# Respreading the attention phase's pipeline: split layer norms, shifted transposes, loads and mask rows, and job banks derived from the schedule

A Trainium2 kernel in raw Bass, reviewed for correctness before it was run.

## The reference

~~~python
import numpy as np
import jax
import jax.numpy as jnp
def _softmax(x, axis=-1):
    return jax.nn.softmax(x, axis=axis)
def _gelu(x):
    return jax.nn.gelu(x, approximate=True)
def _silu(x):
    return jax.nn.silu(x)
def _sigmoid(x):
    return jax.nn.sigmoid(x)
def _layernorm(x, axis=-1, eps=1e-05):
    m = jnp.mean(x, axis=axis, keepdims=True)
    v = jnp.var(x, axis=axis, keepdims=True)
    return (x - m) / jnp.sqrt(v + eps)
def _scatter_add(tgt, idx, src, axis=0):
    return tgt.at[idx].add(src)
def _segment_sum(src, seg, n):
    return jax.ops.segment_sum(src, seg, n)
kernel_name = 'mk_flamingo_gated_d1_seqx_r4_a04bdc'
def setup_inputs(seed: int=0):
    np.random.seed(seed)
    _w = jnp.asarray
    def _rec_inputs():
        import jax
        import jax.numpy as jnp
        _rk = jax.random.key(seed)
        x = -0.0002928 + 1 * jax.random.normal(jax.random.fold_in(_rk, 1), (16, 512, 256), jnp.float32)
        _lenS = 512 - jax.random.randint(jax.random.fold_in(_rk, 7), (16,), 0, max(1, 512 // 4) + 1, jnp.int32)
        _lenS2 = 1601 - jax.random.randint(jax.random.fold_in(_rk, 8), (16,), 0, max(1, 1601 // 4) + 1, jnp.int32)
        _ctx_1024P = jax.random.normal(jax.random.fold_in(_rk, 11), (16, 16, 256), jnp.float32)
        _ctx_1024c = jax.random.dirichlet(jax.random.fold_in(_rk, 511), 0.3 * jnp.ones((16,), jnp.float32), (16, 1601))
        _ctx_1024t = jnp.einsum('bsk,bkd->bsd', _ctx_1024c, _ctx_1024P)
        _ctx_1024t = _ctx_1024t * jax.lax.rsqrt(jnp.mean(jnp.square(_ctx_1024t)) + 1e-12) * 0.953939
        ctx_1024 = -0.000292821 + 1.00034 * (_ctx_1024t + 0.3 * jax.random.normal(jax.random.fold_in(_rk, 611), (16, 1601, 256), jnp.float32))
        _g = jax.random.normal(jax.random.fold_in(_rk, 9001), (2, 1), jnp.float32)
        _g = jnp.sign(_g) * jnp.maximum(jnp.abs(_g), 1.0) + (_g == 0) * 1.0
        g_xattn = _g[0]
        g_ffn = _g[1]
        return (x, ctx_1024, g_xattn, g_ffn)
    x, ctx_1024, g_xattn, g_ffn = _rec_inputs()
    def _L0_xattn_setup():
        import jax, jax.numpy as jnp
        import numpy as np
        HIDDEN = 256
        HEADS = 16
        HEAD_DIM = HIDDEN // HEADS
        SCALE = 1.0 / np.sqrt(HEAD_DIM).astype(np.float32)
        key = jax.random.key(seed)
        ks = jax.random.split(key, 8)
        b, t = (2, 512)
        x = jax.random.normal(ks[0], (b, t, HIDDEN), dtype=jnp.float32)
        context = x
        s = 0.02
        Wq = jax.random.normal(ks[1], (HIDDEN, HIDDEN), dtype=jnp.float32) * s
        Wk = jax.random.normal(ks[2], (HIDDEN, HIDDEN), dtype=jnp.float32) * s
        Wv = jax.random.normal(ks[3], (HIDDEN, HIDDEN), dtype=jnp.float32) * s
        Wo = jax.random.normal(ks[4], (HIDDEN, HIDDEN), dtype=jnp.float32) * s
        bo = jnp.zeros((HIDDEN,), dtype=jnp.float32)
        return {'x': x, 'context': context, 'Wq': Wq, 'Wk': Wk, 'Wv': Wv, 'Wo': Wo, 'bo': bo}
    _L0_xattn_all = _L0_xattn_setup()
    _L0_xattn_in = {k: v for k, v in _L0_xattn_all.items() if k in ('Wq', 'Wk', 'Wv', 'Wo', 'bo')}
    del _L0_xattn_all
    def _L0_ffn_setup():
        import jax, jax.numpy as jnp
        import numpy as np
        CAPACITY = 2
        B, S, D, E, I = (4, 1024, 256, 8, 1024)
        key = jax.random.key(seed)
        k0, k1, k2, k3, k4 = jax.random.split(key, 5)
        x = jax.random.normal(k0, (B, S, D), dtype=jnp.float32)
        gate_w = jax.random.normal(k1, (E, D), dtype=jnp.float32) * 0.006
        w_gate = jax.random.normal(k2, (E, I, D), dtype=jnp.float32) * (1.0 / np.sqrt(D))
        w_up = jax.random.normal(k3, (E, I, D), dtype=jnp.float32) * (1.0 / np.sqrt(D))
        w_down = jax.random.normal(k4, (E, D, I), dtype=jnp.float32) * (1.0 / np.sqrt(I))
        return {'x': x, 'gate_w': gate_w, 'w_gate': w_gate, 'w_up': w_up, 'w_down': w_down}
    _L0_ffn_all = _L0_ffn_setup()
    _L0_ffn_in = {k: v for k, v in _L0_ffn_all.items() if k in ('gate_w', 'w_gate', 'w_up', 'w_down')}
    del _L0_ffn_all
    return {'x': x, 'ctx_1024': ctx_1024, 'g_xattn': g_xattn, 'g_ffn': g_ffn, 'L0_xattn_Wq': _L0_xattn_in['Wq'], 'L0_xattn_Wk': _L0_xattn_in['Wk'], 'L0_xattn_Wv': _L0_xattn_in['Wv'], 'L0_xattn_Wo': _L0_xattn_in['Wo'], 'L0_xattn_bo': _L0_xattn_in['bo'], 'L0_ffn_gate_w': _L0_ffn_in['gate_w'], 'L0_ffn_w_gate': _L0_ffn_in['w_gate'], 'L0_ffn_w_up': _L0_ffn_in['w_up'], 'L0_ffn_w_down': _L0_ffn_in['w_down']}
def reference(x, ctx_1024, g_xattn, g_ffn, L0_xattn_Wq, L0_xattn_Wk, L0_xattn_Wv, L0_xattn_Wo, L0_xattn_bo, L0_ffn_gate_w, L0_ffn_w_gate, L0_ffn_w_up, L0_ffn_w_down):
    import jax
    import jax.numpy as jnp
    def _L0_xattn_ref(x, context, Wq, Wk, Wv, Wo, bo):
        import jax, jax.numpy as jnp
        import numpy as np
        HIDDEN = 256
        HEADS = 16
        HEAD_DIM = HIDDEN // HEADS
        SCALE = 1.0 / np.sqrt(HEAD_DIM).astype(np.float32)
        b, t, c = x.shape
        kv_t = context.shape[1]
        q = x @ Wq.T
        k = context @ Wk.T
        v = context @ Wv.T
        q = q.reshape(b, t, HEADS, HEAD_DIM).transpose(0, 2, 1, 3)
        k = k.reshape(b, kv_t, HEADS, HEAD_DIM).transpose(0, 2, 1, 3)
        v = v.reshape(b, kv_t, HEADS, HEAD_DIM).transpose(0, 2, 1, 3)
        scores = jnp.einsum('bhqd,bhkd->bhqk', q, k) * SCALE
        causal = jnp.tril(jnp.ones((t, kv_t), dtype=bool))
        scores = jnp.where(causal[None, None, :, :], scores, -jnp.inf)
        probs = jax.nn.softmax(scores, axis=-1)
        y = jnp.einsum('bhqk,bhkd->bhqd', probs, v)
        y = y.transpose(0, 2, 1, 3).reshape(b, t, c)
        return y @ Wo.T + bo
    def _L0_ffn_ref(x, gate_w, w_gate, w_up, w_down):
        import jax, jax.numpy as jnp
        import numpy as np
        CAPACITY = 2
        B, S, D = x.shape
        E = gate_w.shape[0]
        k = S // E * CAPACITY
        logits = jnp.einsum('bsd,ed->bse', x, gate_w)
        affinity = jax.nn.softmax(logits, axis=-1)
        affinity = jnp.transpose(affinity, (0, 2, 1))
        gating, idx = jax.lax.top_k(affinity, k)
        bidx = jnp.arange(B)[:, None, None]
        x_in = x[bidx, idx]
        h = jax.nn.silu(jnp.einsum('bekd,eid->beki', x_in, w_gate)) * jnp.einsum('bekd,eid->beki', x_in, w_up)
        x_e = jnp.einsum('beki,edi->bekd', h, w_down)
        out = jnp.zeros_like(x).at[bidx, idx].add(gating[..., None] * x_e)
        return out
    x = x + jnp.tanh(g_xattn[0]) * _L0_xattn_ref(_layernorm(x, axis=-1), ctx_1024, L0_xattn_Wq, L0_xattn_Wk, L0_xattn_Wv, L0_xattn_Wo, L0_xattn_bo)
    x = x + jnp.tanh(g_ffn[0]) * _L0_ffn_ref(_layernorm(x, axis=-1), L0_ffn_gate_w, L0_ffn_w_gate, L0_ffn_w_up, L0_ffn_w_down)
    return x
_drawn_inputs = setup_inputs
def setup_inputs(seed=0):
    import zlib
    import numpy as np
    out = dict(_drawn_inputs(seed))
    spreads = {'L0_xattn_bo': (0.0, 0.1)}
    factors = {'L0_xattn_Wq': 8.0, 'L0_xattn_Wk': 8.0}
    for name, (base, spread) in spreads.items():
        noise = np.random.default_rng([zlib.crc32(name.encode()), seed]).standard_normal(out[name].shape)
        drawn = base * np.exp(spread * noise) if base else spread * noise
        out[name] = jnp.asarray(drawn.astype(out[name].dtype))
    for name, factor in factors.items():
        out[name] = (out[name] * factor).astype(out[name].dtype)
    return out
~~~

## The kernel before

This version passed the check below.

Parts that the change does not touch are left out, as marked.

~~~python
from contextlib import ExitStack
import concourse.bass as bass
from concourse import mybir
ALU = mybir.AluOpType
ACT = mybir.ActivationFunctionType
AX = mybir.AxisListType
F32 = mybir.dt.float32
BF16 = mybir.dt.bfloat16
U32 = mybir.dt.uint32
P = 128
BATCH = 16
T = 512
D = 256
HEADS = 16
HD = D // HEADS
NT = T // P
NH2 = D // P
GROUPS = 4
GH = HEADS // GROUPS
EXPERTS = 8
SLOTS = T // EXPERTS * 2
INNER = 1024
EPS = 1e-5
NEG = -1e30
PRODUCTS = [(c, rw, rs) for c in range(NH2) for rw, rs in ((0, 0), (0, 1), (1, 0))]
STACK = 6 * HD
ROWS = STACK + 2
MAX_UNITS = [(0, 0, 4), (1, 0, 2), (1, 2, 2)] + [(i, h, 1) for i in (2, 3) for h in range(GH)]
NMAX = len(MAX_UNITS)
SC_UNITS = []
for _h in (0, 2):
    SC_UNITS += [(_h, 1, (0,)), (_h, 1, (1, 3)), (_h + 1, 1, (0,)), (_h + 1, 1, (1, 3)), (_h, 2, (2,))]
NSC = len(SC_UNITS)
SC_BANK = [0, 1, 2, 0, 1, 2, 0, 1, 2, 1]
SC_BEFORE = [6 - NSC, 9 - NSC, 8 - NSC, 0, 1, 2, 3, 4, 5, 7]
PWIDTH = [T - P * j for j in range(NT)]
POFF = [0, 512, 1024, 896]
PALL = sum(PWIDTH)
def steps(body, jobs_only=False):
    b = body
    order = []
    extra = {
        0: {0: [("ln1", b + 1)], 1: [("mt", b - 1, 3), ("mt+", b - 1, 3), ("yt", b - 1, 0)],
            2: [("yt+", b - 1, 0), ("yb", b - 2, 1)],
            3: [("yb+", b - 2, 1), ("ln1+", b + 1)], 4: [("mrow", b - 1, 3), ("o", b - 2, 0), ("o+", b - 2, 0)],
            5: [("o", b - 2, 1), ("o+", b - 2, 1)],
            6: [("tx", b + 1, 0), ("tx+", b + 1, 0)], 7: [("tx", b + 1, 1), ("tx+", b + 1, 1)],
            8: [("tc", b + 1, 0), ("tc+", b + 1, 0)], 9: [("tc", b + 1, 1), ("tc+", b + 1, 1)]},
        1: {0: [("stack", b, 2)], 1: [("mt", b, 0), ("mt+", b, 0), ("yt", b - 1, 1)], 2: [("yt+", b - 1, 1)],
            3: [("ln2", b - 2)], 4: [("q", b + 1, 0), ("q+", b + 1, 0)], 6: [("q", b + 1, 1), ("q+", b + 1, 1)],
            7: [("mrow", b, 0)], 8: [("ln2+", b - 2)]},
        2: {0: [("stack", b, 3), ("qstore", b + 1), ("xs", b - 2)],
            1: [("mt", b, 1), ("mt+", b, 1), ("yt", b - 1, 2)], 2: [("yt+", b - 1, 2)],
            3: [("yb", b - 1, 0), ("yb+", b - 1, 0)], 4: [("k", b + 1, 0), ("k+", b + 1, 0)],
            6: [("k", b + 1, 1), ("k+", b + 1, 1)], 7: [("mrow", b, 1)],
            8: [("xt", b - 2, 0), ("xt+", b - 2, 0), ("res", b - 1)],
            9: [("xt", b - 2, 1), ("xt+", b - 2, 1), ("vaug", b)]},
        3: {0: [("kstore", b + 1)], 1: [("mt", b, 2), ("mt+", b, 2), ("yt", b - 1, 3), ("load", b + 2)],
            2: [("yt+", b - 1, 3)], 3: [("ll", b - 2), ("ll+", b - 2)],
            4: [("v", b + 1, 0), ("v+", b + 1, 0)], 5: [("lt", b - 2), ("lt+", b - 2)],
            6: [("v", b + 1, 1), ("v+", b + 1, 1), ("stack", b + 1, 0)], 7: [("mrow", b, 2)],
            8: [("save", b - 2)], 10: [("stack", b + 1, 1)]},
    }
    for g in range(GROUPS):
        sc = (b, g - 2) if g >= 2 else (b - 1, g + 2)
        pv = (b, g - 3) if g >= 3 else (b - 1, g + 1)
        for k in range(NMAX):
            order.append(("max", b, g, k))
            if k < NSC:
                order.append(("sc", *sc, k))
            if k in (1, 3, 5, 7):
                order.append(("pv", *pv, k // 2))
            if k == 8:
                order.append(("pv+", *pv))
            order += extra[g].get(k, [])
    return [p for p in order if not isinstance(p[1], int) or 0 <= p[1] < BATCH]
JOB_ORDER = [("mt", 3), ("yt", 0), ("yb", 1), ("o", 0), ("o", 1), ("tx", 0), ("tx", 1), ("tc", 0), ("tc", 1),
             ("mt", 0), ("yt", 1), ("q", 0), ("q", 1),
             ("mt", 1), ("yt", 2), ("yb", 0), ("k", 0), ("k", 1), ("xt", 0), ("xt", 1),
             ("mt", 2), ("yt", 3), ("ll", 0), ("v", 0), ("lt", 0), ("v", 1)]
JOB_BANK = {job: i % 2 for i, job in enumerate(JOB_ORDER)}
JOBS_A_BATCH = {"yt": 4, "yb": 2, "o": 2, "tx": 2, "tc": 2, "mt": 4, "q": 2, "k": 2, "xt": 2, "ll": 1, "lt": 1, "v": 2}
def key(p):
    return (p[0], p[2] if len(p) > 2 else 0)
def count(b, per, k):
    return b * per + k
def wait(eng, s, value):
    if not isinstance(value, int) or value > 0:
        eng.wait_ge(s, value)
def wait_apart(eng, s, value, passed):
    wait(eng, s, value)
    if not isinstance(value, int):
        eng.sem_inc(passed, 1)
def flamingo(nc, x, ctx_kv, g_xattn, g_ffn, wq, wk, wv, wo, bo, gate_w, w_gate, w_up, w_down, out):
    with ExitStack() as stack:
        def sem(name):
            return stack.enter_context(nc.semaphore(name))
        def sb(ctx, name, shape, dt):
            return ctx.enter_context(nc.sbuf_tensor(name, shape, dt))
        bank = [stack.enter_context(nc.psum_tensor(f"bank{i}", [P, 512], F32)) for i in range(8)]
        max_bank, sc_bank, pv_bank, job_bank = bank[0:2], bank[2:5], bank[5], bank[6:8]
        q_dram = nc.dram_tensor("q_parts", [BATCH, GROUPS, 3, HD * GH, T], BF16, kind="Internal").ap()
        k_dram = nc.dram_tensor("k_parts", [BATCH, GROUPS, 3, HD * GH, T], BF16, kind="Internal").ap()
        m_dram = nc.dram_tensor("m_parts", [BATCH, GROUPS, 2, GH * NT, P], BF16, kind="Internal").ap()
        tok_dram = nc.dram_tensor("tokens", [BATCH * T, 2 * D], BF16, kind="Internal").ap()
        ident = sb(stack, "ident", [P, P], F32)
        identb = sb(stack, "identb", [P, P], BF16)
        aff = sb(stack, "aff", [P, NT, EXPERTS * BATCH], F32)
        tanh_g = sb(stack, "tanh_g", [P, 2], F32)
        passed = {n: sem(f"passed_{n}") for n in ("dve", "pool", "sp")}
        with ExitStack() as ctx:
            attention(nc, ctx, stack, sb, sem, locals())
        with ExitStack() as ctx:
            experts(nc, ctx, sb, sem, locals())
def attention(nc, ctx, stack, sb, sem, g):
# ... lines 116 to 125 left out
    minus_half = sb(ctx, "minus_half", [P, NT], F32)
    x_t = sb(ctx, "x_t", [P, NT, D], F32)
    ctx_t = sb(ctx, "ctx_t", [P, NT, D], F32)
    res_t = sb(ctx, "res_t", [P, NT, D], F32)
    xn = sb(ctx, "xn", [P, NT, D], F32)
    xT = sb(ctx, "xT", [P, 2, NH2, T], BF16)
    cT = sb(ctx, "cT", [P, 2, NH2, T], BF16)
# ... lines 133 to 144 left out
    ynT = sb(ctx, "ynT", [P, 2, NH2, T], BF16)
    x1 = sb(ctx, "x1", [P, NT, D], F32)
    xn2 = sb(ctx, "xn2", [P, NT, D], F32)
    tok = sb(ctx, "tok", [P, NT, 2 * D], BF16)
    xn2T = sb(ctx, "xn2T", [P, NH2, T], F32)
    stats = {n: sb(ctx, f"{n}_stats", [P, NT, 6], F32) for n in ("ln1", "ln2")}
    mean_var = {n: sb(ctx, f"{n}_mv", [P, NT, 2], F32) for n in ("ln1", "ln2")}
    var_eps = {n: sb(ctx, f"{n}_ve", [P, NT], F32) for n in ("ln1", "ln2")}
    rstd = {n: sb(ctx, f"{n}_rstd", [P, NT], F32) for n in ("ln1", "ln2")}
    lmax = sb(ctx, "lmax", [P, NT, 1], F32)
    logit = sb(ctx, "logit", [P, NT, EXPERTS], F32)
# ... lines 156 to 158 left out
    with ExitStack() as tmp:
# ... lines 160 to 163 left out
        loaded, gates_loaded, consts, cast, turned, hi_taken, evac, tanh_done, bias_done = (
            sem(n) for n in ("loaded", "gates_loaded", "consts", "cast", "turned", "hi_taken", "evac", "tanh_done", "bias_done"))
        order = [(n, o) for n in ("wq", "wk", "wv", "wo") for o in range(NH2)]
        def turned_weights(name, o, i, r, src_bank):
            dst, src = wT[name][:, r, i, o * P:(o + 1) * P], src_bank[:, i * P:(i + 1) * P]
            if name in ("wq", "wk"):
                dst = dst.rearrange("p (g d h) -> p g h d", g=2, h=GH)
                src = src.rearrange("p (g h d) -> p g h d", g=2, h=GH)
            return dst, src
        with nc.Block() as block:
            @block.sync
# ... lines 175 to 197 left out
            def _(dve):
                nc.vector.memset(ks[STACK:ROWS, :, :, :], 1.0).then_inc(cast, 1)
                dve.wait_ge(consts, 9)
                nc.vector.tensor_copy(identb[:, :], ident[:, :]).then_inc(cast, 1)
                for n, (name, o) in enumerate(order):
                    dve.wait_ge(hi_taken, n + 1)
                    for i in range(NH2):
                        dst, src = turned_weights(name, o, i, 1, job_bank[n % 2])
                        hi, _ = turned_weights(name, o, i, 0, job_bank[n % 2])
                        last = nc.vector.tensor_tensor(dst, src, hi, ALU.subtract)
                    last.then_inc(evac, 1)
                dve.wait_ge(gates_loaded, 48)
# ... lines 210 to 212 left out
            def _(pe):
                pe.wait_ge(loaded, 80)
                pe.wait_ge(consts, 9)
                for n, (name, o) in enumerate(order):
                    if n >= 2:
                        pe.wait_ge(evac, n - 1)
# ... lines 219 to 221 left out
                    last.then_inc(turned, 1)
                n = len(order)
                pe.wait_ge(evac, n - 1)
                for i in range(NH2):
# ... lines 226 to 262 left out
    lmax_done, lexp_done, lsum_done, lrec_done, aff_done = (
        sem(n) for n in ("lmax_done", "lexp_done", "lsum_done", "lrec_done", "aff_done"))
    def rounds(eng, body):
        for b in (-1, 0, 1, 2):
            for p in steps(b):
# ... lines 268 to 274 left out
    def free_bank(pe, b, p):
# ... lines 276 to 280 left out
        else:
# ... lines 282 to 284 left out
            q = q[-1]
        wait(pe, read[q[0]], count(q[1], JOBS_A_BATCH[q[0]], key(q)[1] + 1))
    with nc.Block() as block:
        @block.sync
        def _(sp):
            def hold(s, value):
                wait_apart(sp, s, value, passed["sp"])
            def load(b):
                hold(ln_done["ln1"], count(b, NT, 0))
                sp.dma_start(x_t[:, :, :], x[b].rearrange("(i p) d -> p i d", p=P)).then_inc(x_loaded, 16)
                hold(filled["tc"], count(b, NH2, 0))
                sp.dma_start(ctx_t[:, :, :], ctx_kv[b][0:T, :].rearrange("(i p) d -> p i d", p=P)).then_inc(ctx_loaded, 16)
            def piece(body, p):
                kind, b = p[0], p[1]
                if kind == "load":
# ... lines 300 to 334 left out
                elif kind == "save":
                    hold(ln_stats["ln2"], count(b, NT, NT))
                    sp.dma_start(out[b].rearrange("(i p) d -> p i d", p=P), x1[:, :, :]).then_inc(x1_stored, 16)
                    hold(tok_lo, count(b, 1, 1))
                    if isinstance(b, int):
                        dst = tok_dram[b * T:(b + 1) * T, :]
                    else:
                        dst = tok_dram[bass.ts(b, T), :]
                    sp.dma_start(dst.rearrange("(i p) d -> p i d", p=P), tok[:, :, :]).then_inc(tok_stored, 16)
            load(0)
            rounds(sp, piece)
            sp.wait_ge(x1_stored, 16 * BATCH)
            sp.wait_ge(tok_stored, 16 * BATCH)
        @block.tensor
        def _(pe):
            def piece(body, p):
                kind, b = p[0], p[1]
                if key(p) in JOB_BANK:
# ... lines 353 to 369 left out
                elif kind == "sc":
# ... lines 371 to 376 left out
                    for h in range(nh):
                        for j in tiles:
                            dst = sc_bank[SC_BANK[k]]
                            nc.tensor.matmul(dst[:, at:at + PWIDTH[j]], ks[:, gr, h0 + h, j * P:(j + 1) * P],
                                             qs[:, gr, h0 + h, j * P:T], start=True, stop=False)
                            last = nc.tensor.matmul(dst[:, at:at + P], identb[:, :], mask_kq[:, :],
                                                    start=False, stop=True)
                            at += PWIDTH[j]
                    last.then_inc(sc_filled, 1)
                elif kind == "pv":
# ... lines 387 to 396 left out
                    if j == NT - 1:
                        last.then_inc(pv_filled, 1)
                elif kind == "mt":
                    gr = p[2]
                    wait(pe, max_read, count(b, GROUPS * NMAX, (gr + 1) * NMAX))
                    nc.tensor.transpose(to[0:GH * NT, 0:P], mx[:, gr % 2, :, :].rearrange("p h i -> p (h i)"),
                                        ident[:, :]).then_inc(filled[kind], 1)
                elif kind == "yt":
                    wait(pe, pv_read, count(b, GROUPS, p[2] + 1))
                    for i in range(NT):
                        last = nc.tensor.transpose(to[:, i * P:(i + 1) * P], yT[:, i * P:(i + 1) * P], ident[:, :])
                    last.then_inc(filled[kind], 1)
                elif kind in ("yb", "tx", "tc", "xt"):
                    half = p[2]
                    src = {"yb": yq, "tx": xn, "tc": ctx_t, "xt": xn2}[kind]
                    if kind == "yb":
                        wait(pe, read["yt"], count(b, GROUPS, 2 * half + 2))
                    elif kind == "tx":
                        wait(pe, ln_done["ln1"], count(b, NT, NT))
                    elif kind == "tc":
                        wait(pe, ctx_loaded, count(b, 16, 16))
                    else:
                        wait(pe, ln_done["ln2"], count(b, NT, NT))
                    for i in range(NT):
                        last = nc.tensor.transpose(to[:, i * P:(i + 1) * P], src[:, i, half * P:(half + 1) * P],
                                                   ident[:, :])
                    last.then_inc(filled[kind], 1)
                elif kind in ("q", "k"):
                    t = p[2]
                    src, made = (xT, "tx") if kind == "q" else (cT, "tc")
                    wait(pe, read[made], count(b, 2, 2))
                    for n, (c, rw, rs) in enumerate(PRODUCTS):
                        last = nc.tensor.matmul(to[:, :], wT["w" + kind][:, rw, c, t * P:(t + 1) * P],
                                                src[:, rs, c, :], start=(n == 0), stop=(n == len(PRODUCTS) - 1))
                    last.then_inc(filled[kind], 1)
                elif kind in ("v", "o"):
                    src, made = (cT, "tc") if kind == "v" else (ynT, "yb")
                    wait(pe, read[made], count(b, 2, 2))
                    for i2 in range(2):
                        i = 2 * p[2] + i2
                        for n, (c, rw, rs) in enumerate(PRODUCTS):
                            last = nc.tensor.matmul(to[:, i2 * D:(i2 + 1) * D], src[:, rs, c, i * P:(i + 1) * P],
                                                    wT["w" + kind][:, rw, c, :], start=(n == 0),
                                                    stop=(n == len(PRODUCTS) - 1))
                    last.then_inc(filled[kind], 1)
                elif kind == "ll":
                    wait(pe, read["xt"], count(b, 2, 2))
                    for c in range(NH2):
                        for i in range(NT):
# ... lines 446 to 448 left out
                    last.then_inc(filled[kind], 1)
                elif kind == "lt":
                    wait(pe, read["ll"], count(b, 1, 1))
                    nc.tensor.transpose(to[:, 0:P], llT[:, :], ident[:, :]).then_inc(filled[kind], 1)
            rounds(pe, piece)
        @block.scalar
        def _(act):
            def piece(body, p):
                kind, b = p[0], p[1]
                job = kind[:-1] if kind.endswith("+") else None
                if job and (job, key(p)[1]) in JOB_BANK:
                    src = job_bank[JOB_BANK[(job, key(p)[1])]]
                if kind == "sc":
                    gr, k = p[2], p[3]
# ... lines 463 to 471 left out
                elif kind == "pv+":
                    n = count(b, GROUPS, p[2])
                    wait(act, pv_filled, n + 1)
                    wait(act, filled["yt"], n)
                    nc.scalar.activation(yT[:, :], pv_bank[:, :], ACT.Copy).then_inc(pv_read, 1)
                elif kind == "mt+":
                    n = count(b, GROUPS, p[2])
                    wait(act, filled["mt"], n + 1)
                    wait(act, mrow_stored, n * 16)
                    nc.scalar.activation(m_parts[:, 0, :], src[0:GH * NT, 0:P], ACT.Copy, scale=-1.0)\
                        .then_inc(hi_done["mt"], 1)
                elif kind in ("tx+", "tc+", "yb+", "xt+"):
                    half = p[2]
                    dst, user, per = {"tx": (xT, "q", 2), "tc": (cT, "v", 2), "yb": (ynT, "o", 2),
                                      "xt": (xn2T, "ll", 1)}[job]
                    wait(act, filled[job], count(b, 2, half + 1))
                    wait(act, filled[user], count(b, per, 0))
                    if job == "xt":
                        nc.scalar.activation(dst[:, half, :], src[:, :], ACT.Copy).then_inc(read[job], 1)
                    else:
                        nc.scalar.activation(dst[:, 0, half, :], src[:, :], ACT.Copy).then_inc(hi_done[job], 1)
                elif kind in ("q+", "k+"):
                    t = p[2]
                    wait(act, filled[job], count(b, 2, t + 1))
                    wait(act, stored[job], count(b, 96, 0))
                    nc.scalar.activation(parts[job][:, 0, t, :], src[:, :], ACT.Copy).then_inc(hi_done[job], 1)
                elif kind == "v+":
                    wait(act, filled["v"], count(b, 2, p[2] + 1))
                    wait(act, vaug_done, count(b, 1, 0))
                    nc.scalar.activation(v_new[:, 2 * p[2]:2 * p[2] + 2, :],
                                         src[:, :].rearrange("p (i d) -> p i d", i=2), ACT.Copy).then_inc(read["v"], 1)
                elif kind == "ll+":
                    wait(act, filled["ll"], count(b, 1, 1))
                    wait(act, filled["lt"], count(b, 1, 0))
                    nc.scalar.activation(llT[:, :], src[:, 0:P], ACT.Copy).then_inc(read["ll"], 1)
                elif kind == "lt+":
                    wait(act, read["lt"], count(b, 1, 1))
                    wait(act, aff_done, count(b, 1, 0))
                    nc.scalar.activation(lexp[:, :, :], logit[:, :, :], ACT.Exp).then_inc(lexp_done, 1)
            rounds(act, piece)
        @block.vector
        def _(dve):
            def norm_stats(n, src, b):
                for i in range(NT):
                    nc.vector.bn_stats(stats[n][:, i, :], src[:, i, :]).then_inc(ln_stats[n], 1)
                wait_apart(dve, ln_stats[n], count(b, NT, NT), passed["dve"])
                for i in range(NT):
                    nc.vector.bn_aggr(mean_var[n][:, i, :], stats[n][:, i, :]).then_inc(ln_aggr[n], 1)
                wait(dve, ln_aggr[n], count(b, NT, NT))
                wait(dve, ln_rstd[n], count(b, 1, 0))
                nc.vector.tensor_scalar_add(var_eps[n][:, :], mean_var[n][:, :, 1], EPS).then_inc(ln_var[n], 1)
            def norm_apply(n, dst, src, b):
                wait(dve, ln_rstd[n], count(b, 1, 1))
                for i in range(NT):
                    nc.vector.tensor_scalar(dst[:, i, :], src[:, i, :], mean_var[n][:, i, 0:1],
                                            rstd[n][:, i:i + 1], ALU.subtract, ALU.mult).then_inc(ln_done[n], 1)
            def piece(body, p):
                kind, b = p[0], p[1]
                job = kind[:-1] if kind.endswith("+") else None
                if job and (job, key(p)[1]) in JOB_BANK:
                    src = job_bank[JOB_BANK[(job, key(p)[1])]]
                if kind == "max":
                    gr, k = p[2], p[3]
                    i, h0, nh = MAX_UNITS[k]
                    w = P * (i + 1)
                    if k == 0:
                        wait(dve, filled["mt"], count(b, GROUPS, gr - 1))
                    wait(dve, max_filled, count(b, GROUPS * NMAX, gr * NMAX + k + 1))
                    nc.vector.tensor_reduce(mx[:, gr % 2, h0:h0 + nh, i], max_bank[(gr * NMAX + k) % 2][
                        :, 0:nh * w].rearrange("p (h w) -> p h w", h=nh), AX.X, ALU.max).then_inc(max_read, 1)
                elif kind == "mt+":
                    wait(dve, hi_done["mt"], count(b, GROUPS, p[2] + 1))
                    nc.vector.scalar_tensor_tensor(m_parts[:, 1, :], src[0:GH * NT, 0:P], -1.0, m_parts[:, 0, :],
                                                   ALU.mult, ALU.subtract).then_inc(read["mt"], 1)
                elif kind in ("tx+", "tc+", "yb+"):
                    half = p[2]
                    dst = {"tx": xT, "tc": cT, "yb": ynT}[job]
                    wait(dve, hi_done[job], count(b, 2, half + 1))
                    nc.vector.tensor_tensor(dst[:, 1, half, :], src[:, :], dst[:, 0, half, :], ALU.subtract)\
                        .then_inc(read[job], 1)
                elif kind in ("q+", "k+"):
                    t = p[2]
                    n = count(b, 4, t + (2 if job == "k" else 0))
                    wait(dve, hi_done[job], count(b, 2, t + 1))
                    wait(dve, rest_split, n - 1)
                    nc.vector.tensor_tensor(rest[:, t, :], src[:, :], parts[job][:, 0, t, :], ALU.subtract)\
                        .then_inc(read[job], 1)
                elif kind == "yt+":
                    gr = p[2]
                    n = count(b, GROUPS, gr + 1)
                    wait(dve, filled["yt"], n)
                    view = src[:, :].rearrange("p (i h c) -> p i h c", i=NT, h=GH)
                    nc.vector.reciprocal(rden[:, :, :, :], view[:, :, :, HD:HD + 1]).then_inc(rden_done, 1)
                    wait(dve, rden_done, n)
                    wait(dve, filled["yb"], count(b, 2, gr // 2 - 1))
                    nc.vector.tensor_tensor(
                        yq[:, :, gr * GH * HD:(gr + 1) * GH * HD].rearrange("p i (h d) -> p i h d", h=GH),
                        view[:, :, :, 0:HD], rden[:, :, :, :].broadcast_to([P, NT, GH, HD]), ALU.mult)\
                        .then_inc(read["yt"], 1)
                elif kind == "o+":
                    t = p[2]
                    wait(dve, filled["o"], count(b, 2, t + 1))
                    wait(dve, res_done, count(b, 1, 1))
                    if t == 0:
                        wait(dve, x1_stored, count(b, 16, 0))
                        wait(dve, ln_done["ln2"], count(b, NT, 0))
                    nc.vector.scalar_tensor_tensor(
                        x1[:, 2 * t:2 * t + 2, :], src[:, :].rearrange("p (i d) -> p i d", i=2), tanh_g[:, 0:1],
                        res_t[:, 2 * t:2 * t + 2, :], ALU.mult, ALU.add).then_inc(read["o"], 1)
                elif kind == "ln1":
                    wait(dve, x_loaded, count(b, 16, 16))
                    norm_stats("ln1", x_t, b)
                elif kind == "ln1+":
                    wait(dve, filled["tx"], count(b, 2, 0))
                    norm_apply("ln1", xn, x_t, b)
                elif kind == "ln2":
                    wait(dve, read["o"], count(b, 2, 2))
                    norm_stats("ln2", x1, b)
                elif kind == "ln2+":
                    wait(dve, filled["xt"], count(b, 2, 0))
                    wait(dve, tok_lo, count(b, 1, 0))
                    norm_apply("ln2", xn2, x1, b)
                elif kind == "vaug":
                    wait(dve, pv_filled, count(b, GROUPS, 0))
                    wait(dve, read["v"], count(b, 2, 2))
                    nc.vector.tensor_copy(v_aug[:, :, :, 0:HD],
                                          v_new[:, :, :].rearrange("p i (h d) -> p i h d", h=HEADS))\
                        .then_inc(vaug_done, 1)
                elif kind == "lt+":
                    wait(dve, filled["lt"], count(b, 1, 1))
                    view = src[:, 0:P].rearrange("p (i e) -> p i e", i=NT)[:, :, 0:EXPERTS]
                    nc.vector.tensor_reduce(lmax[:, :, 0], view, AX.X, ALU.max).then_inc(lmax_done, 1)
                    wait(dve, lmax_done, count(b, 1, 1))
                    wait(dve, lexp_done, count(b, 1, 0))
                    nc.vector.tensor_tensor(logit[:, :, :], view, lmax[:, :, :].broadcast_to([P, NT, EXPERTS]),
                                            ALU.subtract).then_inc(read["lt"], 1)
                    wait(dve, lexp_done, count(b, 1, 1))
                    nc.vector.tensor_reduce(lsum[:, :, 0], lexp[:, :, :], AX.X, ALU.add).then_inc(lsum_done, 1)
                    wait(dve, lsum_done, count(b, 1, 1))
                    nc.vector.reciprocal(lrec[:, :, :], lsum[:, :, :]).then_inc(lrec_done, 1)
                    wait(dve, lrec_done, count(b, 1, 1))
                    dst = aff[:, :, :].rearrange("p i (e b) -> p i e b", b=BATCH)
                    dst = dst[:, :, :, b:b + 1] if isinstance(b, int) else dst[:, :, :, bass.ds(b, 1)]
                    nc.vector.tensor_tensor(dst.rearrange("p i e o -> p i (e o)"), lexp[:, :, :],
                                            lrec[:, :, :].broadcast_to([P, NT, EXPERTS]),
                                            ALU.mult).then_inc(aff_done, 1)
            rounds(dve, piece)
        @block.gpsimd
        def _(pool):
            def piece(body, p):
                kind, b = p[0], p[1]
                if kind in ("ln1", "ln2"):
                    wait(pool, ln_var[kind], count(b, 1, 1))
                    wait(pool, ln_done[kind], count(b, NT, 0))
                    nc.gpsimd.tensor_tensor(out=rstd[kind][:, :], in0=var_eps[kind][:, :], in1=minus_half[:, :],
                                            op=ALU.pow).then_inc(ln_rstd[kind], 1)
                elif kind in ("q+", "k+"):
                    job, t = kind[0], p[2]
                    wait_apart(pool, read[job], count(b, 2, t + 1), passed["pool"])
                    nc.gpsimd.tensor_copy(parts[job][:, 1, t, :], rest[:, t, :]).then_inc(part_mid, 1)
                    wait(pool, part_mid, count(b, 4, t + (2 if job == "k" else 0) + 1))
                    nc.gpsimd.tensor_tensor(out=parts[job][:, 2, t, :], in0=rest[:, t, :],
                                            in1=parts[job][:, 1, t, :], op=ALU.subtract).then_inc(rest_split, 1)
                elif kind == "res":
                    wait(pool, res_loaded, count(b, 16, 16))
                    nc.gpsimd.tensor_tensor(out=res_t[:, :, :], in0=res_t[:, :, :],
                                            in1=bias[:, :].unsqueeze(1).broadcast_to([P, NT, D]),
                                            op=ALU.add).then_inc(res_done, 1)
                elif kind == "xs":
                    wait(pool, ln_done["ln2"], count(b, NT, NT))
                    wait_apart(pool, tok_stored, count(b, 16, 0), passed["pool"])
                    nc.gpsimd.tensor_copy(tok[:, :, 0:D], xn2[:, :, :]).then_inc(tok_hi, 1)
                    wait(pool, tok_hi, count(b, 1, 1))
                    nc.gpsimd.tensor_tensor(out=tok[:, :, D:2 * D], in0=xn2[:, :, :], in1=tok[:, :, 0:D],
                                            op=ALU.subtract).then_inc(tok_lo, 1)
            part_mid = sem("part_mid")
            rounds(pool, piece)
def experts(nc, ctx, sb, sem, g):
    ident, identb, aff, tanh_g, passed = g["ident"], g["identb"], g["aff"], g["tanh_g"], g["passed"]
# ... lines 651 to 653 left out
    CHUNK = BATCH // 4
    CHUNKS = BATCH // CHUNK
    IT = INNER // P
    WJOBS = 12
    ROUNDS = SLOTS // 8
# ... lines 659 to 661 left out
    top_atf = sb(ctx, "top_atf", [P, SLOTS], F32)
    batch_base = sb(ctx, "batch_base", [P, EXPERTS * BATCH], F32)
    row_of = sb(ctx, "row_of", [P, EXPERTS * BATCH], U32)
    gating = sb(ctx, "gating", [P, EXPERTS * BATCH], F32)
    row_now = sb(ctx, "row_now", [P, 2, BATCH], U32)
    gate_now = sb(ctx, "gate_now", [P, 2, BATCH], F32)
    w_raw = {"gate": sb(ctx, "gate_raw", [P, IT, D], F32), "up": sb(ctx, "up_raw", [P, IT, D], F32),
             "down": sb(ctx, "down_raw", [P, NH2, INNER], F32)}
# ... lines 670 to 681 left out
    S = {n: sem(n) for n in names}
# ... lines 683 to 685 left out
    PARTS = ("gate", "up", "down")
    def schedule(pair):
        order = []
        for par in range(2):
            e = pair * 2 + par
            for c in range(CHUNKS):
                nxt = (e, par, c + 1) if c + 1 < CHUNKS else (e + 1, 1 - par, 0)
                aft = (e, par, c + 2) if c + 2 < CHUNKS else (e + 1, 1 - par, c + 2 - CHUNKS)
                last = (e, par, c - 1) if c else (e - 1, 1 - par, CHUNKS - 1)
                if c == 1:
                    order.append(("columns", e + 1, 1 - par, 0))
                order += [("gather", *aft, s) for s in range(CHUNK)]
                for it in range(IT):
                    order.append(("up", e, par, c, it))
                    if it in (0, 2, 4, 6):
                        order.append(("tok", *nxt, it // 2))
                    if it in (1, 3, 5):
                        order.append(("weights", e + 1, 1 - par, 0, 3 * c + it // 2))
                    if it == 7 and c in (1, 2, 3):
                        order.append(("load", e + 2, par, 0, PARTS[c - 1]))
                order += [("down", *last, s) for s in range(CHUNK)]
        return [p for p in order if not isinstance(p[1], int) or 0 <= p[1] < EXPERTS]
    def run(eng, piece, first, final):
        for p in first:
# ... lines 710 to 719 left out
    BEFORE = ([("load", 0, 0, 0, n) for n in PARTS] + [("weights", 0, 0, 0, k) for k in range(WJOBS)]
              + [("load", 1, 1, 0, n) for n in PARTS] + [("columns", 0, 0, 0)]
              + [("gather", 0, 0, c, s) for c in range(2) for s in range(CHUNK)]
              + [("tok", 0, 0, 0, s) for s in range(CHUNK)])
    AFTER = [("down", EXPERTS - 1, 1, CHUNKS - 1, s) for s in range(CHUNK)]
    def is_first(e):
        return isinstance(e, int) and e == 0
    def weights_bank(e, k):
        return tok_bank if is_first(e) and k % 2 else w_bank
    def weights_dst(par, r, k):
        part, q = PARTS[k // 4], k % 4
        if part == "down":
            return w_out[:, par, r, 2 * q:2 * q + 2, :].rearrange("p i d -> p (i d)")
        return w_in[part][:, par, r, q // 2, (q % 2) * 512:(q % 2 + 1) * 512]
    with nc.Block() as block:
        @block.sync
        def _(sp):
            src = {"gate": g["w_gate"], "up": g["w_up"], "down": g["w_down"]}
            def piece(p):
                if p[0] == "load":
                    _, e, _, _, n = p
                    wait(sp, S["w_turned"], (e - 1) * WJOBS + 4 * (PARTS.index(n) + 1))
# ... lines 742 to 745 left out
        def _(pool):
            nc.gpsimd.iota(batch_base[:, :], pattern=[[0, EXPERTS], [T, BATCH]], base=0, channel_multiplier=0,
                           allow_small_or_imprecise_dtypes=True).then_inc(S["base_made"], 1)
            def piece(p):
                kind, e, par, c = p[:4]
                n = e * CHUNKS + c
                if kind == "weights" and is_first(e):
                    k = p[4]
                    wait(pool, S["w_copied"], k + 1)
# ... lines 755 to 943 left out
INPUTS = ["x", "ctx_1024", "g_xattn", "g_ffn", "L0_xattn_Wq", "L0_xattn_Wk", "L0_xattn_Wv", "L0_xattn_Wo",
          "L0_xattn_bo", "L0_ffn_gate_w", "L0_ffn_w_gate", "L0_ffn_w_up", "L0_ffn_w_down"]
def kernel(**inputs):
# ... lines 947 to 951 left out
    for name in INPUTS:
        a = np.ascontiguousarray(inputs[name])
        arrays[f"in_{name}"] = a
        args.append(nc.dram_tensor(f"in_{name}", a.shape, mybir.dt.from_np(a.dtype), kind="ExternalInput").ap())
    args.append(nc.dram_tensor("out_0", (BATCH, T, D), F32, kind="ExternalOutput").ap())
# ... lines 957 to 960 left out
~~~

## The change

The change evens out the work between the row-maximum reductions in the attention rounds. Each layer norm's statistics and apply steps become two half pieces. `ln1` statistics run one round ahead, and the `tc` transposes, the `load` and the `mrow` stores move to emptier or earlier steps. The PSUM bank of each job is now computed from `steps(BATCH // 2)` instead of a hand-kept `JOB_ORDER`, so the schedule has one source.

~~~diff
--- before.py
+++ after.py
@@ -35,32 +35,33 @@
 SC_BEFORE = [6 - NSC, 9 - NSC, 8 - NSC, 0, 1, 2, 3, 4, 5, 7]
 PWIDTH = [T - P * j for j in range(NT)]
 POFF = [0, 512, 1024, 896]
 PALL = sum(PWIDTH)
-def steps(body, jobs_only=False):
+def steps(body):
     b = body
-    order = []
+    order = [("ln1", 0, 0), ("ln1", 0, 1)] if isinstance(b, int) and b == -1 else []
     extra = {
-        0: {0: [("ln1", b + 1)], 1: [("mt", b - 1, 3), ("mt+", b - 1, 3), ("yt", b - 1, 0)],
-            2: [("yt+", b - 1, 0), ("yb", b - 2, 1)],
-            3: [("yb+", b - 2, 1), ("ln1+", b + 1)], 4: [("mrow", b - 1, 3), ("o", b - 2, 0), ("o+", b - 2, 0)],
+        0: {0: [("ln1+", b + 1, 0)], 1: [("mt", b - 1, 3), ("mt+", b - 1, 3), ("yt", b - 1, 0)],
+            2: [("mrow", b - 1, 3), ("yt+", b - 1, 0), ("yb", b - 2, 1)], 3: [("yb+", b - 2, 1)],
+            4: [("o", b - 2, 0), ("o+", b - 2, 0), ("ln1+", b + 1, 1)],
             5: [("o", b - 2, 1), ("o+", b - 2, 1)],
-            6: [("tx", b + 1, 0), ("tx+", b + 1, 0)], 7: [("tx", b + 1, 1), ("tx+", b + 1, 1)],
-            8: [("tc", b + 1, 0), ("tc+", b + 1, 0)], 9: [("tc", b + 1, 1), ("tc+", b + 1, 1)]},
-        1: {0: [("stack", b, 2)], 1: [("mt", b, 0), ("mt+", b, 0), ("yt", b - 1, 1)], 2: [("yt+", b - 1, 1)],
-            3: [("ln2", b - 2)], 4: [("q", b + 1, 0), ("q+", b + 1, 0)], 6: [("q", b + 1, 1), ("q+", b + 1, 1)],
-            7: [("mrow", b, 0)], 8: [("ln2+", b - 2)]},
-        2: {0: [("stack", b, 3), ("qstore", b + 1), ("xs", b - 2)],
-            1: [("mt", b, 1), ("mt+", b, 1), ("yt", b - 1, 2)], 2: [("yt+", b - 1, 2)],
+            7: [("tx", b + 1, 0), ("tx+", b + 1, 0)], 9: [("tx", b + 1, 1), ("tx+", b + 1, 1)]},
+        1: {0: [("stack", b, 2)], 1: [("mt", b, 0), ("mt+", b, 0), ("yt", b - 1, 1)],
+            2: [("mrow", b, 0), ("yt+", b - 1, 1)],
+            3: [("ln2", b - 2, 0)], 4: [("q", b + 1, 0), ("q+", b + 1, 0)], 5: [("ln2", b - 2, 1)],
+            6: [("q", b + 1, 1), ("q+", b + 1, 1)], 7: [("tc", b + 1, 0), ("tc+", b + 1, 0)],
+            8: [("ln2+", b - 2, 0)], 9: [("ln2+", b - 2, 1)]},
+        2: {0: [("stack", b, 3), ("qstore", b + 1), ("xs", b - 2), ("tc", b + 1, 1), ("tc+", b + 1, 1)],
+            1: [("mt", b, 1), ("mt+", b, 1), ("yt", b - 1, 2)], 2: [("mrow", b, 1), ("yt+", b - 1, 2)],
             3: [("yb", b - 1, 0), ("yb+", b - 1, 0)], 4: [("k", b + 1, 0), ("k+", b + 1, 0)],
-            6: [("k", b + 1, 1), ("k+", b + 1, 1)], 7: [("mrow", b, 1)],
+            5: [("load", b + 2)], 6: [("k", b + 1, 1), ("k+", b + 1, 1)],
             8: [("xt", b - 2, 0), ("xt+", b - 2, 0), ("res", b - 1)],
             9: [("xt", b - 2, 1), ("xt+", b - 2, 1), ("vaug", b)]},
-        3: {0: [("kstore", b + 1)], 1: [("mt", b, 2), ("mt+", b, 2), ("yt", b - 1, 3), ("load", b + 2)],
-            2: [("yt+", b - 1, 3)], 3: [("ll", b - 2), ("ll+", b - 2)],
+        3: {0: [("kstore", b + 1)], 1: [("mt", b, 2), ("mt+", b, 2), ("yt", b - 1, 3)],
+            2: [("mrow", b, 2), ("yt+", b - 1, 3)], 3: [("ll", b - 2), ("ll+", b - 2)],
             4: [("v", b + 1, 0), ("v+", b + 1, 0)], 5: [("lt", b - 2), ("lt+", b - 2)],
-            6: [("v", b + 1, 1), ("v+", b + 1, 1), ("stack", b + 1, 0)], 7: [("mrow", b, 2)],
-            8: [("save", b - 2)], 10: [("stack", b + 1, 1)]},
+            6: [("v", b + 1, 1), ("v+", b + 1, 1), ("stack", b + 1, 0)], 7: [("ln1", b + 2, 0)],
+            8: [("save", b - 2)], 9: [("ln1", b + 2, 1)], 10: [("stack", b + 1, 1)]},
     }
     for g in range(GROUPS):
         sc = (b, g - 2) if g >= 2 else (b - 1, g + 2)
         pv = (b, g - 3) if g >= 3 else (b - 1, g + 1)
@@ -73,16 +74,12 @@
             if k == 8:
                 order.append(("pv+", *pv))
             order += extra[g].get(k, [])
     return [p for p in order if not isinstance(p[1], int) or 0 <= p[1] < BATCH]
-JOB_ORDER = [("mt", 3), ("yt", 0), ("yb", 1), ("o", 0), ("o", 1), ("tx", 0), ("tx", 1), ("tc", 0), ("tc", 1),
-             ("mt", 0), ("yt", 1), ("q", 0), ("q", 1),
-             ("mt", 1), ("yt", 2), ("yb", 0), ("k", 0), ("k", 1), ("xt", 0), ("xt", 1),
-             ("mt", 2), ("yt", 3), ("ll", 0), ("v", 0), ("lt", 0), ("v", 1)]
-JOB_BANK = {job: i % 2 for i, job in enumerate(JOB_ORDER)}
-JOBS_A_BATCH = {"yt": 4, "yb": 2, "o": 2, "tx": 2, "tc": 2, "mt": 4, "q": 2, "k": 2, "xt": 2, "ll": 1, "lt": 1, "v": 2}
 def key(p):
     return (p[0], p[2] if len(p) > 2 else 0)
+JOBS_A_BATCH = {"yt": 4, "yb": 2, "o": 2, "tx": 2, "tc": 2, "mt": 4, "q": 2, "k": 2, "xt": 2, "ll": 1, "lt": 1, "v": 2}
+JOB_BANK = {job: i % 2 for i, job in enumerate(key(p) for p in steps(BATCH // 2) if p[0] in JOBS_A_BATCH)}
 def count(b, per, k):
     return b * per + k
 def wait(eng, s, value):
     if not isinstance(value, int) or value > 0:
@@ -510,20 +507,22 @@
                     nc.scalar.activation(lexp[:, :, :], logit[:, :, :], ACT.Exp).then_inc(lexp_done, 1)
             rounds(act, piece)
         @block.vector
         def _(dve):
-            def norm_stats(n, src, b):
-                for i in range(NT):
+            def norm_stats(n, src, b, half):
+                for i in (2 * half, 2 * half + 1):
                     nc.vector.bn_stats(stats[n][:, i, :], src[:, i, :]).then_inc(ln_stats[n], 1)
+                if half == 0:
+                    return
                 wait_apart(dve, ln_stats[n], count(b, NT, NT), passed["dve"])
                 for i in range(NT):
                     nc.vector.bn_aggr(mean_var[n][:, i, :], stats[n][:, i, :]).then_inc(ln_aggr[n], 1)
                 wait(dve, ln_aggr[n], count(b, NT, NT))
                 wait(dve, ln_rstd[n], count(b, 1, 0))
                 nc.vector.tensor_scalar_add(var_eps[n][:, :], mean_var[n][:, :, 1], EPS).then_inc(ln_var[n], 1)
-            def norm_apply(n, dst, src, b):
+            def norm_apply(n, dst, src, b, half):
                 wait(dve, ln_rstd[n], count(b, 1, 1))
-                for i in range(NT):
+                for i in (2 * half, 2 * half + 1):
                     nc.vector.tensor_scalar(dst[:, i, :], src[:, i, :], mean_var[n][:, i, 0:1],
                                             rstd[n][:, i:i + 1], ALU.subtract, ALU.mult).then_inc(ln_done[n], 1)
             def piece(body, p):
                 kind, b = p[0], p[1]
@@ -579,19 +578,19 @@
                         x1[:, 2 * t:2 * t + 2, :], src[:, :].rearrange("p (i d) -> p i d", i=2), tanh_g[:, 0:1],
                         res_t[:, 2 * t:2 * t + 2, :], ALU.mult, ALU.add).then_inc(read["o"], 1)
                 elif kind == "ln1":
                     wait(dve, x_loaded, count(b, 16, 16))
-                    norm_stats("ln1", x_t, b)
+                    norm_stats("ln1", x_t, b, p[2])
                 elif kind == "ln1+":
                     wait(dve, filled["tx"], count(b, 2, 0))
-                    norm_apply("ln1", xn, x_t, b)
+                    norm_apply("ln1", xn, x_t, b, p[2])
                 elif kind == "ln2":
                     wait(dve, read["o"], count(b, 2, 2))
-                    norm_stats("ln2", x1, b)
+                    norm_stats("ln2", x1, b, p[2])
                 elif kind == "ln2+":
                     wait(dve, filled["xt"], count(b, 2, 0))
                     wait(dve, tok_lo, count(b, 1, 0))
-                    norm_apply("ln2", xn2, x1, b)
+                    norm_apply("ln2", xn2, x1, b, p[2])
                 elif kind == "vaug":
                     wait(dve, pv_filled, count(b, GROUPS, 0))
                     wait(dve, read["v"], count(b, 2, 2))
                     nc.vector.tensor_copy(v_aug[:, :, :, 0:HD],
@@ -619,9 +618,9 @@
         @block.gpsimd
         def _(pool):
             def piece(body, p):
                 kind, b = p[0], p[1]
-                if kind in ("ln1", "ln2"):
+                if kind in ("ln1", "ln2") and p[2] == 1:
                     wait(pool, ln_var[kind], count(b, 1, 1))
                     wait(pool, ln_done[kind], count(b, NT, 0))
                     nc.gpsimd.tensor_tensor(out=rstd[kind][:, :], in0=var_eps[kind][:, :], in1=minus_half[:, :],
                                             op=ALU.pow).then_inc(ln_rstd[kind], 1)
~~~

## The check

The check is the build for the chip, then a run in the instruction-level simulator with its race detector on. The run must end, and the outputs must be finite and agree with the reference within bounds. The ways it can end:

A. it passes
B. a data race: two accesses to the same memory (SBUF, PSUM or DRAM) that nothing orders, a PSUM bank conflict among them
C. a semaphore race: a wait that different increments can meet, or an increment or clear that is not ordered with a wait and can change what the wait sees
D. deadlock or hang: instructions wait on each other for ever, whether the build finds the cycle, the simulator stops, or the run times out
E. NaN or inf turns up in an output or on the way
F. wrong values: finite, but they differ from the reference by more than the check allows
G. a read of memory that was never written or still holds another tile's data, or an access out of bounds
H. the build refuses the kernel: no space, an operand or instruction that the hardware rules do not allow, or a check of the builder such as low-precision accumulation
I. the chip stops the program with an error

## The review, before the run

**Job banks.** The new order has 26 jobs a round: 7, 5, 8 and 6 in groups 0 to 3. An even count keeps the alternation whole across rounds. `tc0` and `tc1` move from indices 7 and 8 to 11 and 12. `mt0, yt1, q0, q1` move from 9–12 to 7–10. Every parity is therefore the same as in the old table.

`free_bank` ends in `wait(pe, read[q[0]], ...)` on the previous job of the bank. In round -1 that gives `q0` after `tx0`, `tc0` after `q0`, `tc1` after `q1`, `k0` after `tc1`, `k1` after `tc0`, and `v1` after `v0`. Each read count is reached earlier in the order.

**x_t.** `load(b+2)` does `hold(ln_done["ln1"], count(b, NT, 0))`, which is 4(b+2). Both halves of `ln1+` for b+1 are done by group 0, step 4, and the load stands at group 2, step 5. `ln1` of b+2 waits for `x_loaded` at group 3, steps 7 and 9. The next increment of `x_loaded` needs the next `ln_done`, so no other DMA can satisfy the repeated wait.

**ctx_t and cT.** The load holds `filled["tc"]` at 2(b+2). `tc(b+1, 1)` is at group 2, step 0, ahead of the load. `k` starts at step 4 and waits for both `read["tc"]`. `tc+` still waits for `filled["v"]` before it overwrites `cT`.

**Statistics.** Half 0 returns after two `bn_stats`. Half 1 issues the other two and waits for `count(b, NT, NT)`, so all four are covered.
- The next batch's `stats` writes follow the wait on `ln_aggr`.
- `mean_var` for `ln1` is overwritten only after `x_loaded`, which follows the previous batch's `ln_done`. For `ln2`, `o+` waits for `ln_done["ln2"]` first.
- `var_eps` is guarded by `ln_rstd`.
- Pool acts only on `p[2] == 1`, so there is one `ln_rstd` increment a batch. It still waits for `ln_done` before rewriting `rstd`.
- `wait_apart` is still called once per norm.

**xn and xn2.** Both halves of `ln1+` wait for `filled["tx"]` at 2b. PE does not increment it again until `ln_done` reaches 4b+4. `xt` and `xs` likewise wait for all four of `ln2`.

**First and last rounds.** Batch 0's statistics are put in front only at `b == -1`. Batch 1's come at the end of that round, after `load(1)`. `b + 2` was already the furthest batch in the rounds through `load`, so the dynamic range need not change. The filter drops batch 16.

**Deadlock.** Every changed wait points to an earlier place in the shared order:
- `ln1+` at group 0, step 0, needs Pool's `ln1` from the previous round, group 3, step 9.
- `ln2+` at step 8 needs `ln2` half 1 at step 5. Pool reaches that after `q+` 0, which DVE feeds at step 4.
- SP reaches `load` after `mrow(b,1)`, whose `mt+` is at step 1.

**Mask rows.** `mrow` follows the `mt+` of step 1 in the same group. `read["mt"]` comes from a PE transpose issued after the previous group's `sc` began, so the causal chain does not depend on where SP places the piece. `mrow(b,2)` now precedes `stack(b+1,0)`. They touch different groups, and the per-group order is kept.

**Numerics and build.** The operations and their operands are unchanged. `key` is defined before the comprehension that uses it. The new half index is a plain integer, and `("ln1+", ...)` does not collide with a job key.

**Least trusted.** The omitted bodies of `free_bank` and `mrow` deserve least trust. A leftover use of `JOB_ORDER` or `jobs_only` would stop the build. A semaphore shared between `stack` and `mrow` would notice the swap. The visible `else` / `q = q[-1]` shape fits a search through `steps`, and the old `steps` never used `jobs_only`. Most of the visible semaphores are kept per kind.

Chances: A 90%, B 3%, C 2%, D 2%, E 0.3%, F 0.7%, G 0.5%, H 1.4%, I 0.1%.

Forecast: A

## The result

The version passed the check.

## An earlier try

An earlier version of this change deadlocked:

~~~text
DeadlockException: Deadlock detected!
simulate(): machine quiescent with 17 timeline(s) still parked — deadlock:
  core 0 I-1086: parked on SemWait { wait: SyncWait { sync_type: semaphore, id: 117, ant_name: Some("stack_loaded2"), wait_mode: sem_ge_imm, wait_value: Some(96), wait_reg: None }, receive_overhead_ns: 12 }
  core 0 I-228: parked on SemWait { wait: SyncWait { sync_type: semaphore, id: 132, ant_name: Some("tc_filled"), wait_mode: sem_ge_imm, wait_value: Some(4), wait_reg: None }, receive_overhead_ns: 0 }
  core 0 I-4823: parked on SemWait { wait: SyncWait { sync_type: semaphore, id: 161, ant_name: Some("sc_filled"), wait_mode: sem_ge_imm, wait_value: Some(1), wait_reg: None }, receive_overhead_ns: 8 }
  core 0 I-4825: parked on DeviceAcquire { device: Engine { engine: Activation, component: WAIT_STAGE }, role: OTHER, parts: DeviceParts { mask: 65535, mode: 0 } }
  core 0 I-5969: parked on SemWait { wait: SyncWait { sync_type: semaphore, id: 159, ant_name: Some("max_filled"), wait_mode: sem_ge_imm, wait_value: Some(23), wait_reg: None }, receive_overhead_ns: 7 }
[cut]
~~~

From that version to this one:

~~~diff
--- before.py
+++ after.py
@@ -37,29 +37,29 @@
 POFF = [0, 512, 1024, 896]
 PALL = sum(PWIDTH)
 def steps(body):
     b = body
     order = [("ln1", 0, 0), ("ln1", 0, 1)] if isinstance(b, int) and b == -1 else []
     extra = {
         0: {0: [("ln1+", b + 1, 0)], 1: [("mt", b - 1, 3), ("mt+", b - 1, 3), ("yt", b - 1, 0)],
             2: [("mrow", b - 1, 3), ("yt+", b - 1, 0), ("yb", b - 2, 1)], 3: [("yb+", b - 2, 1)],
             4: [("o", b - 2, 0), ("o+", b - 2, 0), ("ln1+", b + 1, 1)],
-            5: [("o", b - 2, 1), ("o+", b - 2, 1), ("load", b + 2)],
+            5: [("o", b - 2, 1), ("o+", b - 2, 1)],
             7: [("tx", b + 1, 0), ("tx+", b + 1, 0)], 9: [("tx", b + 1, 1), ("tx+", b + 1, 1)]},
         1: {0: [("stack", b, 2)], 1: [("mt", b, 0), ("mt+", b, 0), ("yt", b - 1, 1)],
             2: [("mrow", b, 0), ("yt+", b - 1, 1)],
             3: [("ln2", b - 2, 0)], 4: [("q", b + 1, 0), ("q+", b + 1, 0)], 5: [("ln2", b - 2, 1)],
             6: [("q", b + 1, 1), ("q+", b + 1, 1)], 7: [("tc", b + 1, 0), ("tc+", b + 1, 0)],
             8: [("ln2+", b - 2, 0)], 9: [("ln2+", b - 2, 1)]},
         2: {0: [("stack", b, 3), ("qstore", b + 1), ("xs", b - 2), ("tc", b + 1, 1), ("tc+", b + 1, 1)],
             1: [("mt", b, 1), ("mt+", b, 1), ("yt", b - 1, 2)], 2: [("mrow", b, 1), ("yt+", b - 1, 2)],
             3: [("yb", b - 1, 0), ("yb+", b - 1, 0)], 4: [("k", b + 1, 0), ("k+", b + 1, 0)],
-            6: [("k", b + 1, 1), ("k+", b + 1, 1)],
+            5: [("load", b + 2)], 6: [("k", b + 1, 1), ("k+", b + 1, 1)],
             8: [("xt", b - 2, 0), ("xt+", b - 2, 0), ("res", b - 1)],
             9: [("xt", b - 2, 1), ("xt+", b - 2, 1), ("vaug", b)]},
         3: {0: [("kstore", b + 1)], 1: [("mt", b, 2), ("mt+", b, 2), ("yt", b - 1, 3)],
             2: [("mrow", b, 2), ("yt+", b - 1, 3)], 3: [("ll", b - 2), ("ll+", b - 2)],
             4: [("v", b + 1, 0), ("v+", b + 1, 0)], 5: [("lt", b - 2), ("lt+", b - 2)],
             6: [("v", b + 1, 1), ("v+", b + 1, 1), ("stack", b + 1, 0)], 7: [("ln1", b + 2, 0)],
             8: [("save", b - 2)], 9: [("ln1", b + 2, 1)], 10: [("stack", b + 1, 1)]},
     }
     for g in range(GROUPS):
~~~

## Which parts matter

Each of these was run through the same check:

- the change without its part at lines 39 to 62 (from `def steps(body, jobs_only=False):`) of the kernel before: was refused by the build ("IndexError: tuple index out of range /   line 508, in attention: @block.vector /   line 616, in _: rounds(dve, piece)")
- the change without its part at lines 77 to 85 (from `JOB_ORDER = [("mt", 3), ("yt", 0), ("yb", 1), ("o", 0), ("o", 1), ("tx`) of the kernel before: passed the check

## Why

**Where `load` stands decides the result.** `load(b)` holds two semaphores. The second is `hold(filled["tc"], count(b, NH2, 0))`, so `load(b + 2)` waits for both `tc` transposes of batch b+1. The change moves those transposes from group 0 (steps 8 and 9) to group 1, step 7, and group 2, step 0.

The earlier try put `("load", b + 2)` at group 0, step 5. In code order for body 0 the pieces are:
- `load(2)` at group 0, step 5, on SP;
- `stack(0, 2)` at group 1, step 0, on SP;
- `tc(1, 0)` at group 1, step 7, on PE;
- `max(0, 2, 0)`, the first piece of group 2, on PE;
- `tc(1, 1)`, an extra of group 2, step 0, on PE.

The dump fits this order. `tc_filled` at 4 is `load(2)`'s hold: 2 · 2. `max_filled` at 23 is DVE at `max(0, 2, 0)`, since `NMAX` is 11 and 2 · 11 + 0 + 1 = 23. DVE must have passed the wait at 22, so PE had already issued `tc(1, 0)`, and only `tc(1, 1)` was missing. `sc_filled` at 1 is the first `sc`, also in group 2, step 0.

`stack_loaded2` at 96 is read here as PE waiting for `stack(0, 2)`, which SP issues only after `load(2)`. So SP waits for PE's `tc(1, 1)`, and PE waits for SP's `stack(0, 2)`. The dump prints no engine for that wait and the `stack` code is left out, but the numbers leave little room for another reading.

Moving `load` to group 2, step 5, is the only difference between the two versions. There it follows both `tc` pieces, and `stack(b, 2)` and `stack(b, 3)` as well. Whether a slot between `stack(b, 2)` and `tc(b+1, 1)` would also work was not run.

**Job banks.** `JOB_BANK` now comes from `steps(BATCH // 2)`, a body for which the final filter drops nothing. It lists 26 jobs. `tc` goes from indices 7 and 8 to 11 and 12, and `mt0, yt1, q0, q1` from 9–12 to 7–10, so every parity is kept. The run with the old table left in place passed, which agrees. Moving `tc` by an odd number of places would change banks, and the old table would no longer match the schedule (not run).

**Split norms.** `stats` is complete before `bn_aggr`, because half 1 waits for `count(b, NT, NT)`. Pool acts only when `p[2] == 1`, so `ln_rstd` gains one a batch. Without that test it would gain two, and `wait(dve, ln_rstd[n], count(b, 1, 1))` for batch 1 could pass on batch 0's increments (not run).

`ln1` of batch b+2 stands at group 3, steps 7 and 9. The last reads of batch b+1's `mean_var` stand at group 0, step 4 of the same body. A semaphore chain orders the two: `ln1` of b+2 waits for `x_loaded`, and `load(b + 2)` starts that DMA only after all of batch b+1's `ln_done`. One buffer is therefore enough for this lead.

The pieces and their consumers must change together. With the old `steps`, the build stopped with "IndexError: tuple index out of range" in `rounds(dve, piece)`, because the old tuples have no half index.

**Start of the pipeline.** The prologue `[("ln1", 0, 0), ("ln1", 0, 1)]` at body -1 supplies batch 0. Without it, `ln1+` of batch 0 would wait for an `ln_rstd` that never comes (not run).

**Not settled.** `free_bank`, `stack` and `mrow` are left out. The pass covers the new `mrow` places, but the visible lines do not prove their ordering, and no run isolates them.

## On a chip

No chip run is shown, so neither the chip's result nor the smoother pipeline the change aims at is settled. The job banks are read by ScalarE and VectorE and rewritten by TensorE, and the Trainium skill's page "PSUM — Partial Sum Buffer" says the hardware does not arbitrate such accesses; from the code, only the semaphore chain keeps them apart.

## The review in hindsight

The forecast was right. The deciding step was under `ctx_t`: "`tc(b+1, 1)` is at group 2, step 0, ahead of the load." That is exactly the relation the earlier try broke, and the review worked out the hold value of 2(b+2) behind it. The bank parities were also counted correctly, and the run with the old table agrees.

One weakness is that this relation is spelled out only as a buffer check. The deadlock section covers it by its general sentence and names `mrow` before `load`, but not the `tc` hold, which is the wait that the earlier try turned into a cycle.

The mask-row argument is thin: "the causal chain does not depend on where SP places the piece" leans on lines that are left out. The visible schedule adds a margin, though places in the list do not by themselves order SP against PE. `mrow(b, gr)` comes one group before the first `sc(b, gr)` and three groups after the `sc` of the previous batch for the same `gr`.

The suspicion about a leftover `JOB_ORDER` or `jobs_only` in `free_bank` was fairly marked as open, and the successful build closes it.

## What to carry to other kernels

When a shared schedule is reordered, take every wait of an in-order engine and check that the piece that satisfies it stands earlier in that order, or at least that neither it nor anything queued ahead of it on its own engine needs, directly or through another engine, what the waiting engine issues later. Moving a producer later is as dangerous as moving the waiter earlier: in the earlier try `tc` moved later and `load` moved ahead of it, where it blocked the `stack` loads queued behind it. When a table such as a bank map follows the order, recount its parities. When a piece gains an index, change every consumer with it.
